# A change to a kernel

A Trainium2 kernel in Tile for eight cores. Each change is traced through the code before it is run; then its result is given, and at the end why.

## The inputs

From the reference program:

~~~python
kernel_name = 'mk_adj_resnorm_d4_adj_64_c667c9'
~~~

The reference program's inputs, by name, type and shape, before any split over the cores:

~~~text
x: bfloat16 [8, 2048, 64]
adj: bfloat16 [2048, 2048]
L0_gnn_embedding: bfloat16 [2048, 16]
L0_gnn_weight: bfloat16 [16, 3, 64, 64]
L0_gnn_bias: bfloat16 [16, 64]
L1_gnn_a: bfloat16 [128, 1]
L2_gnn_W: bfloat16 [64, 64]
L2_gnn_b: bfloat16 [64]
L3_gnn_intervention_value: bfloat16 [1, 64]
L3_gnn_W1: bfloat16 [64, 128]
L3_gnn_b1: bfloat16 [64]
L3_gnn_W2: bfloat16 [64, 64]
L3_gnn_b2: bfloat16 [64]
~~~

## The kernel

This version passes the check below.

~~~python
import concourse.bass as bass
from concourse import mybir
BF = mybir.dt.bfloat16
F32 = mybir.dt.float32
ALU = mybir.AluOpType
AF = mybir.ActivationFunctionType
AX = mybir.AxisListType
PSUM = bass.MemoryType.PSUM
GROUP = [list(range(8))]
N, C, T = 2048, 64, 16
EPS = 1e-5
TINY = 2.0 ** -100
def input_shard_spec():
    return {"x": (("core_a", "core_b", "hbm"), None, None)}
def kernel(tc, ins, outs):
    nc = tc.nc
    out = outs[0]
    V, S, P, TE = nc.vector, nc.scalar, nc.gpsimd, nc.tensor
    def mm(o, l, r, start=False, stop=True):
        TE.matmul(o, l, r, start=start, stop=stop, skip_group_check=True)
    c_, p_, w_ = (tc.tile_pool(name="const", bufs=1), tc.tile_pool(name="ps", bufs=1, space=PSUM),
                  tc.tile_pool(name="wk", bufs=1))
    with c_ as c, p_ as psum, w_ as w:
        def ps(tag, name, dt=F32):
            return psum.tile([128, 512 if dt == F32 else 1024], dt, name=name, tag=tag, bufs=2)
        S.preload_act_table_set("natural_log_exp_and_others")
        ident = c.tile([128, 128], BF, name="ident")
        V.memset(ident[:], 0.0)
        P.affine_select(out=ident[:], in_=ident[:], compare_op=ALU.not_equal, fill=1.0, base=0,
                        pattern=[[-1, 128]], channel_multiplier=1)
        AT = c.tile([128, T, N], BF, name="AT")
        xn = c.tile([128, T, C + 1], BF, name="xn", tag="n1")
        embn = c.tile([128, T, 16], BF, name="embn")
        m7 = c.tile([128, 4096], BF, name="m7", tag="M7")
        m6 = c.tile([128, 4096], BF, name="m6", tag="M6")
        w0 = m6[:, 2048:3584].rearrange("p (a b d) -> p a b d", a=8, b=3)
        wv = ins["L0_gnn_weight"].rearrange("(dp d2) k i o -> d2 i dp k o", d2=2)
        def load_AT(g):
            nc.sync.dma_start_transpose(out=AT[:, :, g * 256:(g + 1) * 256], in_=ins["adj"][g * 256:(g + 1) * 256, :])
        nc.sync.dma_start(out=embn[:], in_=ins["L0_gnn_embedding"].rearrange("(p i) d -> p i d", p=128))
        nc.sync.dma_start(out=xn[:, :, 0:C], in_=ins["x"][0].rearrange("(t p) c -> p t c", p=128))
        load_AT(0)
        for d2 in range(2):
            for k in range(3):
                nc.sync.dma_start(out=w0[d2 * 64:(d2 + 1) * 64, :, k, :], in_=wv[d2, :, :, k, :])
        for g in range(1, 8):
            load_AT(g)
        emb2 = m7[:, 2048:3072].rearrange("p (a b d) -> p a b d", a=T, b=2)
        P.memset(emb2, 0.0)
        P.memset(xn[:, :, C:C + 1], 1.0)
        b0 = c.tile([16, C], BF, name="b0")
        P.dma_start(out=b0[:], in_=ins["L0_gnn_bias"][:, :])
        acol = c.tile([64, 2], BF, name="acol")
        P.dma_start(out=acol[:], in_=ins["L1_gnn_a"].rearrange("(two c) one -> c (two one)", two=2))
        W2l = c.tile([64, C], BF, name="W2l")
        P.dma_start(out=W2l[:], in_=ins["L2_gnn_W"][:, :])
        bcol = c.tile([64, 4], BF, name="bcol")
        P.dma_start(out=bcol[:, 0:1], in_=ins["L2_gnn_b"][:].unsqueeze(1))
        P.dma_start(out=bcol[:, 1:2], in_=ins["L3_gnn_b1"][:].unsqueeze(1))
        P.dma_start(out=bcol[:, 2:3], in_=ins["L3_gnn_b2"][:].unsqueeze(1))
        P.dma_start(out=bcol[:, 3:4], in_=ins["L3_gnn_intervention_value"].rearrange("a c -> c a"))
        ivrow = c.tile([1, C], BF, name="ivrow")
        P.dma_start(out=ivrow[:], in_=ins["L3_gnn_intervention_value"][:, :])
        W1n = c.tile([64, 128], BF, name="W1n")
        P.dma_start(out=W1n[:], in_=ins["L3_gnn_W1"][:, :])
        W2n = c.tile([64, C], BF, name="W2n")
        P.dma_start(out=W2n[:], in_=ins["L3_gnn_W2"][:, :])
        sel = m7[0:64, 3072:4096].rearrange("k (a b d) -> k a b d", a=8, b=2)
        for r in range(2):
            V.tensor_copy(sel[32 * r:32 * r + 16].rearrange("k a b c -> k (a b) c"),
                          ident[32 * r:32 * r + 16, 32 * r:32 * r + 16].unsqueeze(2).to_broadcast([16, 16, C]))
        cen = c.tile([64, C], BF, name="cen")
        V.tensor_scalar(out=cen[:], in0=ident[0:64, 0:64], scalar1=1.0 / C, scalar2=None, op0=ALU.subtract)
        idup = c.tile([128, C], BF, name="idup")
        V.tensor_tensor(out=idup[:], in0=ident[:, 0:64], in1=ident[:, 64:128], op=ALU.add)
        zrow = c.tile([1, 512], BF, name="zrow")
        V.memset(zrow[:], 0.0)
        ones = c.tile([128, 128], BF, name="ones")
        V.memset(ones[:], 1.0)
        neg1 = c.tile([128, 1], F32, name="neg1")
        V.memset(neg1[:], -1.0)
        epsc = c.tile([128, 1], F32, name="epsc")
        V.memset(epsc[:], EPS)
        def zero_bank(ap):
            mm(ap, zrow[:, 0:ap.shape[0]], zrow[:, 0:ap.shape[1]], start=True, stop=False)
        for r in range(2):
            V.tensor_copy(emb2[:, :, r, 0:16], embn[:])
        embT = m7[0:64, 0:2048]
        for hh in range(2):
            pt = ps("sm", "eT", BF)
            for i in range(8):
                TE.transpose(pt[0:64, i * 128:(i + 1) * 128], emb2[:, hh * 8 + i].rearrange("p a b -> p (a b)"), ident[:])
            V.tensor_copy(embT.rearrange("k (p i) -> k i p", i=16)[:, hh * 8:(hh + 1) * 8, :],
                          pt[0:64, :].rearrange("k (i p) -> k i p", p=128))
        xd = m6[:, 0:2048].rearrange("p (a b d) -> p a b d", a=T, b=2)
        xT = c.tile([128, N], BF, name="xT", tag="A4")
        for hh in range(2):
            sl = slice(hh * 8, (hh + 1) * 8)
            V.tensor_copy(xd[:, sl], xn[:, sl, 0:C].unsqueeze(2).to_broadcast([128, 8, 2, C]))
        embq = []
        def emb_chunk(q):
            embq.append(w.tile([128, 8, 256], BF, name="embq", tag="eb", bufs=8))
            cols = slice(q * 256, (q + 1) * 256)
            for j in range(2):
                pa, pb = ps("e2", "ebA"), ps("e2", "ebB")
                for i in range(2):
                    for r, pt in enumerate((pa, pb)):
                        dp = 4 * j + 2 * r + i
                        mm(pt[:, i * 256:(i + 1) * 256], sel[32 * r:32 * r + 16, dp].rearrange("k b c -> k (b c)"),
                           embT[32 * r:32 * r + 16, cols], start=True)
                for r, pt in enumerate((pa, pb)):
                    dp = 4 * j + 2 * r
                    S.copy(embq[q][:, dp:dp + 2, :].rearrange("p a b -> p (a b)"), pt[:])
        emb_chunk(0)
        for hh in range(2):
            pt = ps("sm", "xTp", BF)
            for i in range(8):
                TE.transpose(pt[:, i * 128:(i + 1) * 128], xd[:, hh * 8 + i].rearrange("p a b -> p (a b)"), ident[:])
            V.tensor_copy(xT[:, hh * 1024:(hh + 1) * 1024], pt[:])
        emb_chunk(1)
        wc = c.tile([128, 3, 8, C], BF, name="wc")
        for k in (0, 1, 2):
            wf = w.tile([128, 8, C], F32, name="wf", tag="z", bufs=2)
            if k == 0:
                V.tensor_tensor(out=wf[:], in0=w0[:, :, 0, :], in1=w0[:, :, 2, :], op=ALU.subtract)
            else:
                V.tensor_scalar(out=wf[:], in0=w0[:, :, k, :], scalar1=float(k), scalar2=None, op0=ALU.mult)
            wm = w.tile([128, 8], F32, name="wm", tag="ss", bufs=2)
            V.tensor_reduce(out=wm[:], in_=wf[:], op=ALU.add, axis=AX.X)
            V.tensor_scalar(out=wm[:], in0=wm[:], scalar1=1.0 / C, scalar2=None, op0=ALU.mult)
            V.tensor_tensor(out=wc[:, k], in0=wf[:], in1=wm[:].unsqueeze(2).to_broadcast([128, 8, C]), op=ALU.subtract)
        bm = c.tile([16, 1], F32, name="bm")
        V.tensor_reduce(out=bm[:], in_=b0[:], op=ALU.add, axis=AX.X)
        V.tensor_scalar(out=bm[:], in0=bm[:], scalar1=1.0 / C, scalar2=None, op0=ALU.mult)
        b0c = c.tile([16, C], BF, name="b0c")
        V.tensor_scalar(out=b0c[:], in0=b0[:], scalar1=bm[:], scalar2=None, op0=ALU.subtract)
        def small(name, lhsT, rhs, rows=128):
            pt = ps("sm", name)
            mm(pt[0:rows, 0:rhs.shape[1]], lhsT, rhs, start=True)
            sb = c.tile([rows, rhs.shape[1]], BF, name=name + "s")
            V.tensor_copy(sb[:], pt[0:rows, 0:rhs.shape[1]])
            return sb
        def dupcols(name, src):
            t = c.tile([64, 2, C], BF, name=name)
            V.tensor_copy(t[:], src.unsqueeze(1).to_broadcast([64, 2, C]))
            return t[:].rearrange("k a b -> k (a b)")
        def small_matrices():
            W2ld = dupcols("W2ld", W2l[:])
            W2nd = dupcols("W2nd", W2n[:])
            bb = c.tile([64, 2, 128], BF, name="bb")
            V.tensor_copy(bb[:, 0, :], bcol[:, 0:1].to_broadcast([64, 128]))
            V.tensor_copy(bb[:, 1, :], bcol[:, 2:3].to_broadcast([64, 128]))
            L2W = small("L2W", W2ld, cen[:])
            L2b = small("L2b", bb[:, 0, :], cen[:])
            L3W2 = small("L3W2", W2nd, cen[:])
            L3b2 = small("L3b2", bb[:, 1, :], cen[:])
            W1T = []
            for k in range(2):
                pt = ps("sm", "w1t", BF)
                for h in range(2):
                    TE.transpose(pt[h * 64:(h + 1) * 64, 0:64], W1n[:, k * 64:(k + 1) * 64], ident[0:64, 0:64])
                sb = c.tile([128, C], BF, name=f"W1T{k}")
                V.tensor_copy(sb[:], pt[:, 0:64])
                W1T.append(sb)
            Um = small("Um", W2nd, W1T[0][0:64, :])
            Vm = small("Vm", W2nd, W1T[1][0:64, :])
            gb = small("gb", bb[:, 1, :], W1T[1][0:64, :])
            b1c = c.tile([128, 2], F32, name="b1c")
            w1ad = dupcols("w1ad", W1T[0][0:64, :])
            iddup = dupcols("iddup", ident[0:64, 0:64])
            pt = ps("sm", "b1p")
            mm(pt[:, 0:1], iddup, bcol[:, 1:2], start=True)
            mm(pt[:, 1:2], iddup, bcol[:, 1:2], start=True, stop=False)
            mm(pt[:, 1:2], w1ad, bcol[:, 2:3])
            V.tensor_copy(b1c[:], pt[:, 0:2])
            a1b = c.tile([64, 128], BF, name="a1b")
            V.tensor_copy(a1b[:], acol[:, 0:1].to_broadcast([64, 128]))
            return L2W, L2b, L3W2, L3b2, W1T, Um, Vm, gb, b1c, a1b
        R0 = [ps("r", "R0") for _ in range(2)]
        T2 = [ps("t2", "T2") for _ in range(2)]
        for t_ in R0 + T2:
            zero_bank(t_[:])
        def r_slot(t):
            return R0[t // 8][:, (t % 8) * 64:(t % 8 + 1) * 64]
        def z_chunk(k, src, q, eng, tag):
            z = w.tile([128, 8, 256], BF, name="z" + tag, tag=tag, bufs=2)
            eng.tensor_tensor(out=z[:], in0=embq[q][:], in1=src.unsqueeze(1).to_broadcast([128, 8, 256]), op=ALU.mult)
            for i in range(2):
                for dp in range(8):
                    mm(r_slot(q * 2 + i), z[:, dp, i * 128:(i + 1) * 128], wc[:, k, dp, :])
        for t in range(T):
            mm(r_slot(t), xT[0:64, t * 128:(t + 1) * 128], cen[:])
            mm(r_slot(t), embT[0:16, t * 128:(t + 1) * 128], b0c[:])
        MT = []
        T1 = c.tile([128, T, 2, C], BF, name="T1d", tag="T1d")
        rsum = c.tile([128, T], F32, name="rsum")
        def t2_pair(p, m):
            for h in range(2):
                q = 2 * p + h
                mm(T2[p // 2][h * 64:(h + 1) * 64, (p % 2) * 256:(p % 2 + 1) * 256], T1[:, m, 0, :],
                   AT[:, m, q * 256:(q + 1) * 256])
        def z0(q, eng):
            z_chunk(0, xT[:, q * 256:(q + 1) * 256], q, eng, "z0" if eng is P else "z")
        for q in range(8):
            pt = ps("sm", "t1p")
            for i in range(2):
                t = 2 * q + i
                for m in range(T):
                    mm(pt[:, i * 65:(i + 1) * 65], AT[:, m, t * 128:(t + 1) * 128], xn[:, m, :],
                       start=(m == 0), stop=(m == T - 1))
            pv = pt[:, 0:130].rearrange("p (a b) -> p a b", b=65)
            S.copy(T1[:, 2 * q:2 * q + 2], pv[:, :, 0:C].unsqueeze(2).to_broadcast([128, 2, 2, C]))
            V.tensor_copy(rsum[:, 2 * q:2 * q + 2].unsqueeze(2), pv[:, :, C:C + 1])
            if q < 6:
                emb_chunk(q + 2)
            t1T = w.tile([128, 256], BF, name="t1T", tag="tt", bufs=4)
            pt = ps("sm", "t1Tp", BF)
            for i in range(2):
                TE.transpose(pt[:, i * 128:(i + 1) * 128], T1[:, 2 * q + i].rearrange("p a b -> p (a b)"), ident[:])
            V.tensor_copy(t1T[:], pt[:, 0:256])
            if q % 2:
                p = q // 2
                for m in range(4 * p):
                    t2_pair(p, m)
                for pp_ in range(p + 1):
                    for m in range(4 * p, 4 * p + 4):
                        t2_pair(pp_, m)
            z_chunk(1, t1T[:], q, V, "z")
            z0(q, V if q in (0, 1) else P)
            MT.append(c.tile([128, T, 256], BF, name="MT", tag=f"M{q}"))
            V.tensor_scalar(out=MT[q][:], in0=AT[:, :, q * 256:(q + 1) * 256],
                            scalar1=0.5, scalar2=None, op0=ALU.is_gt)
            if q == 1:
                L2W, L2b, L3W2, L3b2, W1T, Um, Vm, gb, b1c, a1b = small_matrices()
        def rstd(cen_sq, n, name):
            ss = w.tile([128, 8], F32, name=name + "s", tag="ss", bufs=2)
            V.tensor_reduce(out=ss[:, 0:n], in_=cen_sq, op=ALU.add, axis=AX.X)
            rs = w.tile([128, 8], F32, name=name + "r", tag="rs", bufs=2)
            S.activation(rs[:, 0:n], ss[:, 0:n], AF.Ln, scale=1.0 / C, bias=epsc[:])
            S.activation(rs[:, 0:n], rs[:, 0:n], AF.Exp, scale=-0.5)
            return rs[:, 0:n].unsqueeze(2).to_broadcast([128, n, C])
        def ln(dst, r, name):
            sq = w.tile([128, 4, C], F32, name=name + "q", tag="f", bufs=4)
            S.activation(sq[:].rearrange("p a b -> p (a b)"), r, AF.Square)
            V.tensor_tensor(out=dst, in0=r.rearrange("p (a b) -> p a b", b=C), in1=rstd(sq[:], 4, name), op=ALU.mult)
        h1 = c.tile([128, T, C], BF, name="h1")
        G = c.tile([128, N], BF, name="G", tag="A4")
        H = c.tile([128, T], F32, name="H")
        E2 = c.tile([128, T], F32, name="E2")
        Eh = c.tile([128, T, C + 1], BF, name="Eh", tag="n1")
        for p in range(4):
            for h in range(2):
                t2T = w.tile([128, 256], BF, name="t2T", tag="tt", bufs=4)
                src = T2[p // 2][h * 64:(h + 1) * 64, (p % 2) * 256:(p % 2 + 1) * 256]
                S.copy(t2T[0:64, :], src)
                S.copy(t2T[64:128, :], src)
                q = 2 * p + h
                z_chunk(2, t2T[:], q, P if q in (1, 4) else V, "z0" if q in (1, 4) else "z")
            sl, cs = slice(4 * p, 4 * p + 4), slice(p * 512, (p + 1) * 512)
            ln(h1[:, sl], R0[p // 2][:, (p % 2) * 256:(p % 2 + 1) * 256], "l0")
            h1T = w.tile([64, 512], BF, name="h1T", tag="h1T", bufs=2)
            pt = ps("sm", "h1Tp", BF)
            for i in range(4):
                TE.transpose(pt[0:64, i * 128:(i + 1) * 128], h1[:, 4 * p + i, :], ident[:])
            S.copy(h1T[:], pt[0:64, 0:512])
            pt = ps("sm", "s1p")
            mm(pt[:], a1b[:], h1T[:], start=True)
            S.activation(G[:, cs], pt[:], AF.Exp, scale=-0.8)
            s2 = ps("sm", "s2p")
            for i in range(4):
                t = 4 * p + i
                mm(s2[:, i:i + 1], h1T[:, i * 128:(i + 1) * 128], acol[:, 1:2], start=True)
            S.activation(H[:, sl], s2[:, 0:4], AF.Exp, scale=-0.8)
            S.activation(E2[:, sl], s2[:, 0:4], AF.Exp)
            P.tensor_tensor(out=Eh[:, sl, 0:C], in0=h1[:, sl], in1=E2[:, sl].unsqueeze(2).to_broadcast([128, 4, C]), op=ALU.mult)
            P.tensor_copy(Eh[:, sl, C:C + 1], E2[:, sl].unsqueeze(2))
        hsd = c.tile([1, 4, C + 1], BF, name="hsd")
        V.memset(hsd[:], N * TINY)
        POOL_U = ({1, 4}, {1, 4})
        ACT_U = ({0, 2, 3, 5, 6}, {0, 2, 3, 6})
        def l1_post(o, q):
            sl = slice(4 * q, 4 * q + 4)
            o = o[:, 0:260].rearrange("p (a b) -> p a b", b=C + 1)
            bc = lambda a: a.unsqueeze(2).to_broadcast([128, 4, C])
            rd = w.tile([128, 4], F32, name="rd", tag="rd", bufs=2)
            V.reciprocal(out=rd[:], in_=o[:, :, C])
            u = w.tile([128, 4, C], F32, name="u", tag="f", bufs=4)
            V.tensor_tensor(out=u[:], in0=o[:, :, 0:C], in1=bc(rd[:]), op=ALU.mult)
            e = w.tile([128, 4, C], F32, name="e", tag="f", bufs=4)
            S.activation(e[:], u[:], AF.Exp)
            V.scalar_tensor_tensor(out=e[:], in0=e[:], scalar=1.0, in1=h1[:, sl, :], op0=ALU.min, op1=ALU.add)
            V.scalar_tensor_tensor(out=u[:], in0=u[:], scalar=0.0, in1=e[:], op0=ALU.max, op1=ALU.add)
            mu = w.tile([128, 4], F32, name="mu", tag="mu", bufs=2)
            V.tensor_reduce(out=mu[:], in_=u[:], op=ALU.add, axis=AX.X)
            V.tensor_scalar(out=mu[:], in0=mu[:], scalar1=1.0 / C, scalar2=None, op0=ALU.mult)
            V.tensor_tensor(out=u[:], in0=u[:], in1=bc(mu[:]), op=ALU.subtract)
            S.activation(e[:], u[:], AF.Square)
            V.tensor_tensor(out=h2[:, sl, :], in0=u[:], in1=rstd(e[:], 4, "l1"), op=ALU.mult)
            P.tensor_tensor(out=h2b[:, sl, :], in0=h2[:, sl, :], in1=L2b[:].unsqueeze(1).to_broadcast([128, 4, C]), op=ALU.add)
        for hf in range(2):
            O = [ps("e2" if hf else "t2", "O") for _ in range(2)]
            for o in O:
                zero_bank(o[:, 0:260])
            for jp in range(8):
                act, eng = jp in ACT_U[hf], (P if jp in POOL_U[hf] else V)
                pm = w.tile([128, 2, 1024], BF, name="pm", tag="eb", bufs=8)
                pp = w.tile([128, 2, 1024], BF, name="pp", tag="z0" if jp % 2 else "z", bufs=2)
                g = G[:, hf * 1024:(hf + 1) * 1024]
                for jj in range(2):
                    j = 2 * jp + jj
                    if act:
                        S.activation(pm[:, jj, :], g, AF.Relu, scale=H[:, j:j + 1], bias=neg1[:])
                    else:
                        V.tensor_scalar(out=pm[:, jj, :], in0=g, scalar1=H[:, j:j + 1], scalar2=1.0, op0=ALU.mult, op1=ALU.max)
                for q in range(4):
                    eng.tensor_tensor(out=pp[:, :, q * 256:(q + 1) * 256], in0=pm[:, :, q * 256:(q + 1) * 256],
                                      in1=MT[hf * 4 + q][:, 2 * jp:2 * jp + 2, :], op=ALU.mult)
                for jj in range(2):
                    j = 2 * jp + jj
                    for t in range(8):
                        slot = O[t // 4][:, (t % 4) * 65:(t % 4 + 1) * 65]
                        if act:
                            mm(slot, MT[hf * 4 + t // 2][:, j, (t % 2) * 128:(t % 2 + 1) * 128], Eh[:, j, :])
                        mm(slot, pp[:, jj, t * 128:(t + 1) * 128], Eh[:, j, :])
            if hf == 0:
                hs = ps("sm", "hs")
                for t in range(T):
                    mm(hs[0:1, 0:C], ones[:, 0:1], h1[:, t, :], start=(t == 0), stop=(t == T - 1))
                S.activation(hsd[:, :, 0:C], hs[0:1, 0:C].unsqueeze(1).to_broadcast([1, 4, C]), AF.Copy, scale=TINY)
            for i in range(2):
                mm(O[i][:, 0:260], ones[0:1, :], hsd[:].rearrange("k a b -> k (a b)"))
            if hf == 0:
                m0 = c.tile([128, 2, T, C], BF, name="m0", tag="M0")
                h2, h2b = m0[:, 0], m0[:, 1]
            for i in range(2):
                l1_post(O[i], hf * 2 + i)
        rdeg = c.tile([128, T], F32, name="rdeg")
        V.tensor_scalar(out=rdeg[:], in0=rsum[:], scalar1=1.0, scalar2=None, op0=ALU.add)
        V.reciprocal(out=rdeg[:], in_=rdeg[:])
        rdb = c.tile([128, 1024], BF, name="rdb", tag="T1d")
        for b in range(2):
            pt = ps("sm", "rdp")
            for t in range(8 * b, 8 * b + 8):
                h, i = (t // 4) % 2, t % 4
                dg = w.tile([128, 128], BF, name="dg", tag="dg", bufs=2)
                P.tensor_scalar(out=dg[:], in0=ident[:], scalar1=rdeg[:, t:t + 1], scalar2=1.0, op0=ALU.mult, op1=ALU.mult)
                mm(pt[h * 64:(h + 1) * 64, i * 128:(i + 1) * 128], ones[:, 0:64], dg[:], start=True)
            S.copy(rdb[:, b * 512:(b + 1) * 512], pt[:])
        def apply_A(acc, src, ms, b, start=False):
            for m in ms:
                for h in range(2):
                    q = 2 * b + h
                    mm(acc[b][h * 64:(h + 1) * 64, :], src[m], AT[:, m, q * 512:(q + 1) * 512], start=(start and m == ms[0]))
        LO, HI = list(range(8)), list(range(8, 16))
        acc = [ps("r", "l2a") for _ in range(2)]
        h2l = [h2[:, m, :] for m in range(T)]
        def add_self(b):
            for i in range(4):
                for h in range(2):
                    mm(acc[b][h * 64:(h + 1) * 64, i * 128:(i + 1) * 128], h2[:, 8 * b + 4 * h + i, :], ident[:])
        apply_A(acc, h2l, LO, 0, True)
        apply_A(acc, h2l, LO, 1, True)
        add_self(0)
        m1 = c.tile([128, 4, 1024], BF, name="m1", tag="M1")
        agT, h3T, v0T = m1[:, 0], m1[:, 1], m1[:, 2]
        h3 = m1[:, 3].rearrange("p (a b) -> p a b", b=C)
        v00 = c.tile([128, C], BF, name="v00")
        for b in range(2):
            apply_A(acc, h2l, HI, b)
            if b:
                add_self(1)
            cs = slice(b * 512, (b + 1) * 512)
            for hc in range(2):
                ch = slice(b * 512 + hc * 256, b * 512 + (hc + 1) * 256)
                V.tensor_tensor(out=agT[:, ch], in0=acc[b][:, hc * 256:(hc + 1) * 256], in1=rdb[:, ch], op=ALU.mult)
            tp = ps("e2", "h3Tp", BF)
            for h in range(2):
                q = 2 * b + h
                rq = ps("sm", "rq")
                mm(rq[:, 0:256], ident[:], h2b[:, 4 * q:4 * q + 4, :].rearrange("p a b -> p (a b)"), start=True, stop=False)
                for i in range(4):
                    mm(rq[:, i * 64:(i + 1) * 64], agT[h * 64:(h + 1) * 64, b * 512 + i * 128:b * 512 + (i + 1) * 128],
                       L2W[h * 64:(h + 1) * 64, :])
                ln(h3[:, 4 * q:4 * q + 4, :], rq[:, 0:256], "l2")
                for i in range(4):
                    TE.transpose(tp[h * 64:(h + 1) * 64, i * 128:(i + 1) * 128], h3[:, 4 * q + i, :], ident[:])
                if q == 0:
                    P.tensor_copy(v00[:], h3[:, 0, :])
                    P.tensor_copy(v00[0:1, :], ivrow[:])
            S.copy(h3T[:, cs], tp[:, 0:512])
            P.tensor_copy(v0T[:, cs], h3T[:, cs])
            if b == 0:
                P.tensor_copy(v0T[0:64, 0:1], bcol[:, 3:4])
        pk = c.tile([128, 4, 1024], BF, name="pk", tag="M2")
        eT, hT = pk[:, 0, :], pk[:, 1, :]
        acc = [ps("t2", "ea") for _ in range(2)]
        v0l = [v00[:]] + [h3[:, m, :] for m in range(1, T)]
        apply_A(acc, v0l, LO, 0, True)
        apply_A(acc, v0l, LO, 1, True)
        def g_half(g, hT, b):
            for h in range(2):
                q = 2 * b + h
                gp = ps("sm", "gp")
                for i in range(4):
                    mm(gp[:, i * 64:(i + 1) * 64], hT[h * 64:(h + 1) * 64, b * 512 + i * 128:b * 512 + (i + 1) * 128],
                       Vm[h * 64:(h + 1) * 64, :], start=True)
                V.tensor_tensor(out=g[:, q * 4:(q + 1) * 4, :], in0=gp[:, 0:256].rearrange("p (a b) -> p a b", b=C),
                                in1=gb[:].unsqueeze(1).to_broadcast([128, 4, C]), op=ALU.add)
        m3 = c.tile([128, 4, 1024], BF, name="m3", tag="M3")
        g = m3[:, 0].rearrange("p (a b) -> p a b", b=C)
        for b in range(2):
            cs = slice(b * 512, (b + 1) * 512)
            apply_A(acc, v0l, HI, b)
            S.copy(eT[:, cs], acc[b][:])
            pre = ps("r", "pre1")
            for h in range(2):
                hs_ = slice(h * 64, (h + 1) * 64)
                mm(pre[hs_, :], W1T[0][hs_, :], v0T[hs_, cs], start=True, stop=False)
                mm(pre[hs_, :], W1T[1][hs_, :], eT[hs_, cs])
            S.activation(hT[:, cs], pre[:], AF.Relu, bias=b1c[:, 0:1])
            g_half(g, hT, b)
        for step in range(2):
            acc = [ps("e2" if step else "r", "sa") for _ in range(2)]
            hTn = pk[:, 2 + step, :]
            gl = [g[:, m, :] for m in range(T)]
            gn = m3[:, 1].rearrange("p (a b) -> p a b", b=C) if step == 0 else None
            for b in range(2):
                cs = slice(b * 512, (b + 1) * 512)
                for h in range(2):
                    hs_ = slice(h * 64, (h + 1) * 64)
                    mm(acc[b][hs_, :], Um[hs_, :], hT[hs_, cs], start=True, stop=False)
            apply_A(acc, gl, LO, 0)
            apply_A(acc, gl, LO, 1)
            for b in range(2):
                cs = slice(b * 512, (b + 1) * 512)
                apply_A(acc, gl, HI, b)
                S.activation(hTn[:, cs], acc[b][:], AF.Relu, bias=b1c[:, 1:2])
                if gn is not None:
                    g_half(gn, hTn, b)
            hT, g = hTn, gn
        for b in range(2):
            y = m3[:, 2 + b, 0:512].rearrange("p (q i c) -> p q i c", q=2, i=4)
            every = c.tile([128, 8, 512], BF, name="every", tag=f"M{4 + b}")
            for h in range(2):
                hs_ = slice(h * 64, (h + 1) * 64)
                rq = ps("sm", "rqf")
                mm(rq[:, 0:256], ident[:], L3b2[:].unsqueeze(1).to_broadcast([128, 4, C]), start=True, stop=False)
                for i in range(4):
                    cols = slice(b * 512 + i, (b + 1) * 512, 4)
                    o = rq[:, i * 64:(i + 1) * 64]
                    mm(o, h3T[hs_, cols], idup[hs_, :])
                    mm(o, hT[hs_, cols], L3W2[hs_, :])
                ln(y[:, h], rq[:, 0:256], "lf")
            with tc.collective(replica_groups=GROUP, shared_outs=[every[:]], sems=1) as cc:
                (recv,) = cc.sems
                inc = cc.remote_dma_broadcast_einops(every[:], y.rearrange("p q i c -> p (q i c)"), remote_sem=recv,
                                                     repeat="R p f -> S p R f")
                cc.wait_inc(recv, inc, acquire=[every[:]])
            for bt in range(8):
                nc.sync.dma_start(
                    out=out[bt, b * 1024:(b + 1) * 1024, :].rearrange("(q p i) c -> p q (i c)", q=2, p=128),
                    in_=every[:, bt, :].rearrange("p (q f) -> p q f", q=2))
~~~

## The check

Each version is built for the chip and then run in the instruction-level simulator with its race detector on. The run must end, and the outputs must be finite and agree with the reference within bounds. A version can fail by a data race, a semaphore race, a deadlock, NaN or inf, wrong values, a read of memory that it has not written, or a refusal by the build. The simulator fills memory that was never written with NaN and refuses most reads of bytes that still belong to an earlier tile. Tile gives a tile its slot at its first write; tiles of one tag take their slots in the order in which the code first writes them, while other ready work may be reordered; a deadlock over slots is found when the kernel is built.

## Change 1, to the kernel above

~~~diff
--- before.py
+++ after.py
@@ -23,31 +23,34 @@
     with c_ as c, p_ as psum, w_ as w:
         def ps(tag, name, dt=F32):
             return psum.tile([128, 512 if dt == F32 else 1024], dt, name=name, tag=tag, bufs=2)
+        AT = c.tile([128, T, N], BF, name="AT")
+        xn = c.tile([128, T, C + 1], BF, name="xn", tag="n1")
+        embn = c.tile([128, T, 16], BF, name="embn")
+        mc = c.tile([128, 8192], BF, name="mc", tag="MC")
+        embT = mc[0:64, 0:2048]
+        emb2 = mc[:, 2048:3072].rearrange("p (a b d) -> p a b d", a=T, b=2)
+        sel = mc[0:64, 3072:4096].rearrange("k (a b d) -> k a b d", a=8, b=2)
+        xd = mc[:, 4096:6144].rearrange("p (a b d) -> p a b d", a=T, b=2)
+        w0 = mc[:, 6144:7680].rearrange("p (a b d) -> p a b d", a=8, b=3)
+        wv = ins["L0_gnn_weight"].rearrange("(dp d2) k i o -> d2 i dp k o", d2=2)
+        order = tc.manual_schedule()
+        order.__enter__()
+        def load_AT(g):
+            nc.sync.dma_start_transpose(out=AT[:, :, g * 256:(g + 1) * 256], in_=ins["adj"][g * 256:(g + 1) * 256, :])
+        nc.sync.dma_start(out=embn[:], in_=ins["L0_gnn_embedding"].rearrange("(p i) d -> p i d", p=128))
+        nc.sync.dma_start(out=xn[:, :, 0:C], in_=ins["x"][0].rearrange("(t p) c -> p t c", p=128))
+        load_AT(0)
+        for k in (1, 0, 2):
+            for d2 in range(2):
+                nc.sync.dma_start(out=w0[d2 * 64:(d2 + 1) * 64, :, k, :], in_=wv[d2, :, :, k, :])
+        for g in range(1, 8):
+            load_AT(g)
         S.preload_act_table_set("natural_log_exp_and_others")
         ident = c.tile([128, 128], BF, name="ident")
         V.memset(ident[:], 0.0)
         P.affine_select(out=ident[:], in_=ident[:], compare_op=ALU.not_equal, fill=1.0, base=0,
                         pattern=[[-1, 128]], channel_multiplier=1)
-        AT = c.tile([128, T, N], BF, name="AT")
-        xn = c.tile([128, T, C + 1], BF, name="xn", tag="n1")
-        embn = c.tile([128, T, 16], BF, name="embn")
-        m7 = c.tile([128, 4096], BF, name="m7", tag="M7")
-        m6 = c.tile([128, 4096], BF, name="m6", tag="M6")
-        w0 = m6[:, 2048:3584].rearrange("p (a b d) -> p a b d", a=8, b=3)
-        wv = ins["L0_gnn_weight"].rearrange("(dp d2) k i o -> d2 i dp k o", d2=2)
-        def load_AT(g):
-            nc.sync.dma_start_transpose(out=AT[:, :, g * 256:(g + 1) * 256], in_=ins["adj"][g * 256:(g + 1) * 256, :])
-        nc.sync.dma_start(out=embn[:], in_=ins["L0_gnn_embedding"].rearrange("(p i) d -> p i d", p=128))
-        nc.sync.dma_start(out=xn[:, :, 0:C], in_=ins["x"][0].rearrange("(t p) c -> p t c", p=128))
-        load_AT(0)
-        for d2 in range(2):
-            for k in range(3):
-                nc.sync.dma_start(out=w0[d2 * 64:(d2 + 1) * 64, :, k, :], in_=wv[d2, :, :, k, :])
-        for g in range(1, 8):
-            load_AT(g)
-        emb2 = m7[:, 2048:3072].rearrange("p (a b d) -> p a b d", a=T, b=2)
-        P.memset(emb2, 0.0)
-        P.memset(xn[:, :, C:C + 1], 1.0)
+        V.memset(emb2, 0.0)
         b0 = c.tile([16, C], BF, name="b0")
         P.dma_start(out=b0[:], in_=ins["L0_gnn_bias"][:, :])
         acol = c.tile([64, 2], BF, name="acol")
@@ -65,14 +68,6 @@
         P.dma_start(out=W1n[:], in_=ins["L3_gnn_W1"][:, :])
         W2n = c.tile([64, C], BF, name="W2n")
         P.dma_start(out=W2n[:], in_=ins["L3_gnn_W2"][:, :])
-        sel = m7[0:64, 3072:4096].rearrange("k (a b d) -> k a b d", a=8, b=2)
-        for r in range(2):
-            V.tensor_copy(sel[32 * r:32 * r + 16].rearrange("k a b c -> k (a b) c"),
-                          ident[32 * r:32 * r + 16, 32 * r:32 * r + 16].unsqueeze(2).to_broadcast([16, 16, C]))
-        cen = c.tile([64, C], BF, name="cen")
-        V.tensor_scalar(out=cen[:], in0=ident[0:64, 0:64], scalar1=1.0 / C, scalar2=None, op0=ALU.subtract)
-        idup = c.tile([128, C], BF, name="idup")
-        V.tensor_tensor(out=idup[:], in0=ident[:, 0:64], in1=ident[:, 64:128], op=ALU.add)
         zrow = c.tile([1, 512], BF, name="zrow")
         V.memset(zrow[:], 0.0)
         ones = c.tile([128, 128], BF, name="ones")
@@ -81,22 +76,32 @@
         V.memset(neg1[:], -1.0)
         epsc = c.tile([128, 1], F32, name="epsc")
         V.memset(epsc[:], EPS)
+        hsd = c.tile([1, 4, C + 1], BF, name="hsd")
+        V.memset(hsd[:], N * TINY)
+        cen = c.tile([64, C], BF, name="cen")
+        V.tensor_scalar(out=cen[:], in0=ident[0:64, 0:64], scalar1=1.0 / C, scalar2=None, op0=ALU.subtract)
         def zero_bank(ap):
             mm(ap, zrow[:, 0:ap.shape[0]], zrow[:, 0:ap.shape[1]], start=True, stop=False)
+        R0 = [ps("r", "R0") for _ in range(2)]
+        T2 = [ps("t2", "T2") for _ in range(2)]
+        for t_ in R0 + T2:
+            zero_bank(t_[:])
         for r in range(2):
             V.tensor_copy(emb2[:, :, r, 0:16], embn[:])
-        embT = m7[0:64, 0:2048]
+        for r in range(2):
+            V.tensor_copy(sel[32 * r:32 * r + 16].rearrange("k a b c -> k (a b) c"),
+                          ident[32 * r:32 * r + 16, 32 * r:32 * r + 16].unsqueeze(2).to_broadcast([16, 16, C]))
         for hh in range(2):
             pt = ps("sm", "eT", BF)
             for i in range(8):
                 TE.transpose(pt[0:64, i * 128:(i + 1) * 128], emb2[:, hh * 8 + i].rearrange("p a b -> p (a b)"), ident[:])
-            V.tensor_copy(embT.rearrange("k (p i) -> k i p", i=16)[:, hh * 8:(hh + 1) * 8, :],
-                          pt[0:64, :].rearrange("k (i p) -> k i p", p=128))
-        xd = m6[:, 0:2048].rearrange("p (a b d) -> p a b d", a=T, b=2)
+            (S.copy if hh else V.tensor_copy)(embT.rearrange("k (p i) -> k i p", i=16)[:, hh * 8:(hh + 1) * 8, :],
+                                              pt[0:64, :].rearrange("k (i p) -> k i p", p=128))
         xT = c.tile([128, N], BF, name="xT", tag="A4")
         for hh in range(2):
             sl = slice(hh * 8, (hh + 1) * 8)
             V.tensor_copy(xd[:, sl], xn[:, sl, 0:C].unsqueeze(2).to_broadcast([128, 8, 2, C]))
+        V.memset(xn[:, :, C:C + 1], 1.0)
         embq = []
         def emb_chunk(q):
             embq.append(w.tile([128, 8, 256], BF, name="embq", tag="eb", bufs=8))
@@ -119,7 +124,7 @@
             V.tensor_copy(xT[:, hh * 1024:(hh + 1) * 1024], pt[:])
         emb_chunk(1)
         wc = c.tile([128, 3, 8, C], BF, name="wc")
-        for k in (0, 1, 2):
+        def weights(k):
             wf = w.tile([128, 8, C], F32, name="wf", tag="z", bufs=2)
             if k == 0:
                 V.tensor_tensor(out=wf[:], in0=w0[:, :, 0, :], in1=w0[:, :, 2, :], op=ALU.subtract)
@@ -129,78 +134,83 @@
             V.tensor_reduce(out=wm[:], in_=wf[:], op=ALU.add, axis=AX.X)
             V.tensor_scalar(out=wm[:], in0=wm[:], scalar1=1.0 / C, scalar2=None, op0=ALU.mult)
             V.tensor_tensor(out=wc[:, k], in0=wf[:], in1=wm[:].unsqueeze(2).to_broadcast([128, 8, C]), op=ALU.subtract)
+        def r_slot(t):
+            return R0[t // 8][:, (t % 8) * 64:(t % 8 + 1) * 64]
+        def z_mul(src, q, eng):
+            tag = "z0" if eng is P else "z"
+            z = w.tile([128, 8, 256], BF, name="z" + tag, tag=tag, bufs=2)
+            eng.tensor_tensor(out=z[:], in0=embq[q][:], in1=src.unsqueeze(1).to_broadcast([128, 8, 256]), op=ALU.mult)
+            return z
+        def z_mm(z, k, q):
+            for i in range(2):
+                for dp in range(8):
+                    mm(r_slot(q * 2 + i), z[:, dp, i * 128:(i + 1) * 128], wc[:, k, dp, :])
+        def z0(q, eng):
+            return z_mul(xT[:, q * 256:(q + 1) * 256], q, eng)
+        T1 = c.tile([128, T, 2, C], BF, name="T1d", tag="T1d")
+        rsum = c.tile([128, T], F32, name="rsum")
+        MT = [c.tile([128, T, 1024], BF, name="MA", tag="MA"), c.tile([128, T, 512], BF, name="MB", tag="MB"), None]
+        def mask(q):
+            lo = q * 256
+            if q == 6:
+                MT[2] = c.tile([128, T, 512], BF, name="MCm", tag="MC")
+            dst = MT[0][:, :, lo:lo + 256] if q < 4 else MT[q // 2 - 1][:, :, (q % 2) * 256:(q % 2 + 1) * 256]
+            V.tensor_scalar(out=dst, in0=AT[:, :, lo:lo + 256], scalar1=0.5, scalar2=None, op0=ALU.is_gt)
+        def t2_pair(p, m):
+            for h in range(2):
+                q = 2 * p + h
+                mm(T2[p // 2][h * 64:(h + 1) * 64, (p % 2) * 256:(p % 2 + 1) * 256], T1[:, m, 0, :],
+                   AT[:, m, q * 256:(q + 1) * 256])
+        def dupcols(name, src):
+            t = c.tile([64, 2, C], BF, name=name)
+            V.tensor_copy(t[:], src.unsqueeze(1).to_broadcast([64, 2, C]))
+            return t[:].rearrange("k a b -> k (a b)")
+        sm = {}
+        def small_a():
+            W2ld = dupcols("W2ld", W2l[:])
+            sm["W2nd"] = dupcols("W2nd", W2n[:])
+            bb = c.tile([64, 2, 128], BF, name="bb")
+            V.tensor_copy(bb[:, 0, :], bcol[:, 0:1].to_broadcast([64, 128]))
+            V.tensor_copy(bb[:, 1, :], bcol[:, 2:3].to_broadcast([64, 128]))
+            sm["bb"] = bb
+            sm["iddup"] = dupcols("iddup", ident[0:64, 0:64])
+            sm["a1b"] = c.tile([64, 128], BF, name="a1b")
+            V.tensor_copy(sm["a1b"][:], acol[:, 0:1].to_broadcast([64, 128]))
+            sm["idup"] = c.tile([128, C], BF, name="idup")
+            V.tensor_tensor(out=sm["idup"][:], in0=ident[:, 0:64], in1=ident[:, 64:128], op=ALU.add)
+            pt = ps("sm", "sa")
+            for i, l in enumerate((W2ld, bb[:, 0, :], sm["W2nd"], bb[:, 1, :])):
+                mm(pt[:, i * 64:(i + 1) * 64], l, cen[:], start=True)
+            sa = c.tile([128, 4, C], BF, name="sma")
+            V.tensor_copy(sa[:].rearrange("p a b -> p (a b)"), pt[:, 0:256])
+            sm["a"] = sa
+            pt = ps("sm", "w1t", BF)
+            for k in range(2):
+                for h in range(2):
+                    TE.transpose(pt[h * 64:(h + 1) * 64, k * 64:(k + 1) * 64], W1n[:, k * 64:(k + 1) * 64], ident[0:64, 0:64])
+            sm["W1T"] = c.tile([128, 2, C], BF, name="W1T")
+            V.tensor_copy(sm["W1T"][:].rearrange("p a b -> p (a b)"), pt[:, 0:128])
+            sm["w1ad"] = dupcols("w1ad", sm["W1T"][0:64, 0, :])
+        def small_b():
+            W1T, bb, W2nd = sm["W1T"], sm["bb"], sm["W2nd"]
+            pt = ps("sm", "sb")
+            mm(pt[:, 0:128], W2nd, W1T[0:64].rearrange("p a b -> p (a b)"), start=True)
+            mm(pt[:, 128:192], bb[:, 1, :], W1T[0:64, 1, :], start=True)
+            mm(pt[:, 192:193], sm["iddup"], bcol[:, 1:2], start=True)
+            mm(pt[:, 193:194], sm["iddup"], bcol[:, 1:2], start=True, stop=False)
+            mm(pt[:, 193:194], sm["w1ad"], bcol[:, 2:3])
+            sb = c.tile([128, 3, C], BF, name="smb")
+            V.tensor_copy(sb[:].rearrange("p a b -> p (a b)"), pt[:, 0:192])
+            sm["b"] = sb
+            sm["b1c"] = c.tile([128, 2], F32, name="b1c")
+            V.tensor_copy(sm["b1c"][:], pt[:, 192:194])
         bm = c.tile([16, 1], F32, name="bm")
         V.tensor_reduce(out=bm[:], in_=b0[:], op=ALU.add, axis=AX.X)
         V.tensor_scalar(out=bm[:], in0=bm[:], scalar1=1.0 / C, scalar2=None, op0=ALU.mult)
         b0c = c.tile([16, C], BF, name="b0c")
         V.tensor_scalar(out=b0c[:], in0=b0[:], scalar1=bm[:], scalar2=None, op0=ALU.subtract)
-        def small(name, lhsT, rhs, rows=128):
-            pt = ps("sm", name)
-            mm(pt[0:rows, 0:rhs.shape[1]], lhsT, rhs, start=True)
-            sb = c.tile([rows, rhs.shape[1]], BF, name=name + "s")
-            V.tensor_copy(sb[:], pt[0:rows, 0:rhs.shape[1]])
-            return sb
-        def dupcols(name, src):
-            t = c.tile([64, 2, C], BF, name=name)
-            V.tensor_copy(t[:], src.unsqueeze(1).to_broadcast([64, 2, C]))
-            return t[:].rearrange("k a b -> k (a b)")
-        def small_matrices():
-            W2ld = dupcols("W2ld", W2l[:])
-            W2nd = dupcols("W2nd", W2n[:])
-            bb = c.tile([64, 2, 128], BF, name="bb")
-            V.tensor_copy(bb[:, 0, :], bcol[:, 0:1].to_broadcast([64, 128]))
-            V.tensor_copy(bb[:, 1, :], bcol[:, 2:3].to_broadcast([64, 128]))
-            L2W = small("L2W", W2ld, cen[:])
-            L2b = small("L2b", bb[:, 0, :], cen[:])
-            L3W2 = small("L3W2", W2nd, cen[:])
-            L3b2 = small("L3b2", bb[:, 1, :], cen[:])
-            W1T = []
-            for k in range(2):
-                pt = ps("sm", "w1t", BF)
-                for h in range(2):
-                    TE.transpose(pt[h * 64:(h + 1) * 64, 0:64], W1n[:, k * 64:(k + 1) * 64], ident[0:64, 0:64])
-                sb = c.tile([128, C], BF, name=f"W1T{k}")
-                V.tensor_copy(sb[:], pt[:, 0:64])
-                W1T.append(sb)
-            Um = small("Um", W2nd, W1T[0][0:64, :])
-            Vm = small("Vm", W2nd, W1T[1][0:64, :])
-            gb = small("gb", bb[:, 1, :], W1T[1][0:64, :])
-            b1c = c.tile([128, 2], F32, name="b1c")
-            w1ad = dupcols("w1ad", W1T[0][0:64, :])
-            iddup = dupcols("iddup", ident[0:64, 0:64])
-            pt = ps("sm", "b1p")
-            mm(pt[:, 0:1], iddup, bcol[:, 1:2], start=True)
-            mm(pt[:, 1:2], iddup, bcol[:, 1:2], start=True, stop=False)
-            mm(pt[:, 1:2], w1ad, bcol[:, 2:3])
-            V.tensor_copy(b1c[:], pt[:, 0:2])
-            a1b = c.tile([64, 128], BF, name="a1b")
-            V.tensor_copy(a1b[:], acol[:, 0:1].to_broadcast([64, 128]))
-            return L2W, L2b, L3W2, L3b2, W1T, Um, Vm, gb, b1c, a1b
-        R0 = [ps("r", "R0") for _ in range(2)]
-        T2 = [ps("t2", "T2") for _ in range(2)]
-        for t_ in R0 + T2:
-            zero_bank(t_[:])
-        def r_slot(t):
-            return R0[t // 8][:, (t % 8) * 64:(t % 8 + 1) * 64]
-        def z_chunk(k, src, q, eng, tag):
-            z = w.tile([128, 8, 256], BF, name="z" + tag, tag=tag, bufs=2)
-            eng.tensor_tensor(out=z[:], in0=embq[q][:], in1=src.unsqueeze(1).to_broadcast([128, 8, 256]), op=ALU.mult)
-            for i in range(2):
-                for dp in range(8):
-                    mm(r_slot(q * 2 + i), z[:, dp, i * 128:(i + 1) * 128], wc[:, k, dp, :])
-        for t in range(T):
-            mm(r_slot(t), xT[0:64, t * 128:(t + 1) * 128], cen[:])
-            mm(r_slot(t), embT[0:16, t * 128:(t + 1) * 128], b0c[:])
-        MT = []
-        T1 = c.tile([128, T, 2, C], BF, name="T1d", tag="T1d")
-        rsum = c.tile([128, T], F32, name="rsum")
-        def t2_pair(p, m):
-            for h in range(2):
-                q = 2 * p + h
-                mm(T2[p // 2][h * 64:(h + 1) * 64, (p % 2) * 256:(p % 2 + 1) * 256], T1[:, m, 0, :],
-                   AT[:, m, q * 256:(q + 1) * 256])
-        def z0(q, eng):
-            z_chunk(0, xT[:, q * 256:(q + 1) * 256], q, eng, "z0" if eng is P else "z")
+        zz = {0: z0(0, V)}
+        pend = []
         for q in range(8):
             pt = ps("sm", "t1p")
             for i in range(2):
@@ -211,27 +221,52 @@
             pv = pt[:, 0:130].rearrange("p (a b) -> p a b", b=65)
             S.copy(T1[:, 2 * q:2 * q + 2], pv[:, :, 0:C].unsqueeze(2).to_broadcast([128, 2, 2, C]))
             V.tensor_copy(rsum[:, 2 * q:2 * q + 2].unsqueeze(2), pv[:, :, C:C + 1])
-            if q < 6:
-                emb_chunk(q + 2)
+            p = q // 2
+            if q % 2:
+                for m in range(4 * p):
+                    t2_pair(p, m)
+            for a_ in pend:
+                z_mm(*a_)
+            pend = []
+            if q == 0:
+                for t in range(T):
+                    mm(r_slot(t), xT[0:64, t * 128:(t + 1) * 128], cen[:])
+                    mm(r_slot(t), embT[0:16, t * 128:(t + 1) * 128], b0c[:])
             t1T = w.tile([128, 256], BF, name="t1T", tag="tt", bufs=4)
             pt = ps("sm", "t1Tp", BF)
             for i in range(2):
                 TE.transpose(pt[:, i * 128:(i + 1) * 128], T1[:, 2 * q + i].rearrange("p a b -> p (a b)"), ident[:])
             V.tensor_copy(t1T[:], pt[:, 0:256])
             if q % 2:
-                p = q // 2
-                for m in range(4 * p):
-                    t2_pair(p, m)
                 for pp_ in range(p + 1):
                     for m in range(4 * p, 4 * p + 4):
                         t2_pair(pp_, m)
-            z_chunk(1, t1T[:], q, V, "z")
-            z0(q, V if q in (0, 1) else P)
-            MT.append(c.tile([128, T, 256], BF, name="MT", tag=f"M{q}"))
-            V.tensor_scalar(out=MT[q][:], in0=AT[:, :, q * 256:(q + 1) * 256],
-                            scalar1=0.5, scalar2=None, op0=ALU.is_gt)
+            if q < 6:
+                emb_chunk(q + 2)
+                zz[q + 2] = z0(q + 2, P)
+            z = z_mul(t1T[:], q, V)
+            pend.append((z, 1, q))
+            if q == 0:
+                weights(1)
+                weights(0)
+                pend.append((zz[0], 0, 0))
             if q == 1:
-                L2W, L2b, L3W2, L3b2, W1T, Um, Vm, gb, b1c, a1b = small_matrices()
+                pend.append((z0(1, V), 0, 1))
+                weights(2)
+            if 2 <= q < 6:
+                pend.append((zz[q], 0, q))
+            if q == 3:
+                small_a()
+            if q == 4:
+                small_b()
+            if q == 1:
+                mask(0)
+            if q >= 1:
+                mask(q)
+        L2W, L2b, L3W2, L3b2 = (sm["a"][:, i, :] for i in range(4))
+        W1T = [sm["W1T"][:, k, :] for k in range(2)]
+        Um, Vm, gb = (sm["b"][:, i, :] for i in range(3))
+        b1c, a1b, idup = sm["b1c"], sm["a1b"], sm["idup"]
         def rstd(cen_sq, n, name):
             ss = w.tile([128, 8], F32, name=name + "s", tag="ss", bufs=2)
             V.tensor_reduce(out=ss[:, 0:n], in_=cen_sq, op=ALU.add, axis=AX.X)
@@ -248,6 +283,9 @@
         H = c.tile([128, T], F32, name="H")
         E2 = c.tile([128, T], F32, name="E2")
         Eh = c.tile([128, T, C + 1], BF, name="Eh", tag="n1")
+        order.__exit__(None, None, None)
+        for a_ in pend + [(zz[6], 0, 6), (zz[7], 0, 7)]:
+            z_mm(*a_)
         for p in range(4):
             for h in range(2):
                 t2T = w.tile([128, 256], BF, name="t2T", tag="tt", bufs=4)
@@ -255,7 +293,7 @@
                 S.copy(t2T[0:64, :], src)
                 S.copy(t2T[64:128, :], src)
                 q = 2 * p + h
-                z_chunk(2, t2T[:], q, P if q in (1, 4) else V, "z0" if q in (1, 4) else "z")
+                z_mm(z_mul(t2T[:], q, P if q == 3 else V), 2, q)
             sl, cs = slice(4 * p, 4 * p + 4), slice(p * 512, (p + 1) * 512)
             ln(h1[:, sl], R0[p // 2][:, (p % 2) * 256:(p % 2 + 1) * 256], "l0")
             h1T = w.tile([64, 512], BF, name="h1T", tag="h1T", bufs=2)
@@ -274,8 +312,6 @@
             S.activation(E2[:, sl], s2[:, 0:4], AF.Exp)
             P.tensor_tensor(out=Eh[:, sl, 0:C], in0=h1[:, sl], in1=E2[:, sl].unsqueeze(2).to_broadcast([128, 4, C]), op=ALU.mult)
             P.tensor_copy(Eh[:, sl, C:C + 1], E2[:, sl].unsqueeze(2))
-        hsd = c.tile([1, 4, C + 1], BF, name="hsd")
-        V.memset(hsd[:], N * TINY)
         POOL_U = ({1, 4}, {1, 4})
         ACT_U = ({0, 2, 3, 5, 6}, {0, 2, 3, 6})
         def l1_post(o, q):
@@ -296,7 +332,7 @@
             V.tensor_tensor(out=u[:], in0=u[:], in1=bc(mu[:]), op=ALU.subtract)
             S.activation(e[:], u[:], AF.Square)
             V.tensor_tensor(out=h2[:, sl, :], in0=u[:], in1=rstd(e[:], 4, "l1"), op=ALU.mult)
-            P.tensor_tensor(out=h2b[:, sl, :], in0=h2[:, sl, :], in1=L2b[:].unsqueeze(1).to_broadcast([128, 4, C]), op=ALU.add)
+            P.tensor_tensor(out=h2b[:, sl, :], in0=h2[:, sl, :], in1=L2b.unsqueeze(1).to_broadcast([128, 4, C]), op=ALU.add)
         for hf in range(2):
             O = [ps("e2" if hf else "t2", "O") for _ in range(2)]
             for o in O:
@@ -312,15 +348,15 @@
                         S.activation(pm[:, jj, :], g, AF.Relu, scale=H[:, j:j + 1], bias=neg1[:])
                     else:
                         V.tensor_scalar(out=pm[:, jj, :], in0=g, scalar1=H[:, j:j + 1], scalar2=1.0, op0=ALU.mult, op1=ALU.max)
-                for q in range(4):
-                    eng.tensor_tensor(out=pp[:, :, q * 256:(q + 1) * 256], in0=pm[:, :, q * 256:(q + 1) * 256],
-                                      in1=MT[hf * 4 + q][:, 2 * jp:2 * jp + 2, :], op=ALU.mult)
+                for M, lo, hi in ([(MT[0], 0, 1024)], [(MT[1], 0, 512), (MT[2], 512, 1024)])[hf]:
+                    eng.tensor_tensor(out=pp[:, :, lo:hi], in0=pm[:, :, lo:hi], in1=M[:, 2 * jp:2 * jp + 2, :], op=ALU.mult)
                 for jj in range(2):
                     j = 2 * jp + jj
                     for t in range(8):
                         slot = O[t // 4][:, (t % 4) * 65:(t % 4 + 1) * 65]
                         if act:
-                            mm(slot, MT[hf * 4 + t // 2][:, j, (t % 2) * 128:(t % 2 + 1) * 128], Eh[:, j, :])
+                            M = MT[0][:, j, t * 128:(t + 1) * 128] if hf == 0 else MT[1 + t // 4][:, j, (t % 4) * 128:(t % 4 + 1) * 128]
+                            mm(slot, M, Eh[:, j, :])
                         mm(slot, pp[:, jj, t * 128:(t + 1) * 128], Eh[:, j, :])
             if hf == 0:
                 hs = ps("sm", "hs")
@@ -330,8 +366,8 @@
             for i in range(2):
                 mm(O[i][:, 0:260], ones[0:1, :], hsd[:].rearrange("k a b -> k (a b)"))
             if hf == 0:
-                m0 = c.tile([128, 2, T, C], BF, name="m0", tag="M0")
-                h2, h2b = m0[:, 0], m0[:, 1]
+                late = c.tile([128, 14, T, C], BF, name="late", tag="MA")
+                h2, h2b = late[:, 0], late[:, 1]
             for i in range(2):
                 l1_post(O[i], hf * 2 + i)
         rdeg = c.tile([128, T], F32, name="rdeg")
@@ -361,9 +397,9 @@
         apply_A(acc, h2l, LO, 0, True)
         apply_A(acc, h2l, LO, 1, True)
         add_self(0)
-        m1 = c.tile([128, 4, 1024], BF, name="m1", tag="M1")
-        agT, h3T, v0T = m1[:, 0], m1[:, 1], m1[:, 2]
-        h3 = m1[:, 3].rearrange("p (a b) -> p a b", b=C)
+        flat = lambda k: late[:, k].rearrange("p a b -> p (a b)")
+        agT, h3T, v0T = flat(2), flat(3), flat(4)
+        h3 = late[:, 5]
         v00 = c.tile([128, C], BF, name="v00")
         for b in range(2):
             apply_A(acc, h2l, HI, b)
@@ -391,8 +427,7 @@
             P.tensor_copy(v0T[:, cs], h3T[:, cs])
             if b == 0:
                 P.tensor_copy(v0T[0:64, 0:1], bcol[:, 3:4])
-        pk = c.tile([128, 4, 1024], BF, name="pk", tag="M2")
-        eT, hT = pk[:, 0, :], pk[:, 1, :]
+        eT, hT = flat(6), flat(7)
         acc = [ps("t2", "ea") for _ in range(2)]
         v0l = [v00[:]] + [h3[:, m, :] for m in range(1, T)]
         apply_A(acc, v0l, LO, 0, True)
@@ -405,9 +440,8 @@
                     mm(gp[:, i * 64:(i + 1) * 64], hT[h * 64:(h + 1) * 64, b * 512 + i * 128:b * 512 + (i + 1) * 128],
                        Vm[h * 64:(h + 1) * 64, :], start=True)
                 V.tensor_tensor(out=g[:, q * 4:(q + 1) * 4, :], in0=gp[:, 0:256].rearrange("p (a b) -> p a b", b=C),
-                                in1=gb[:].unsqueeze(1).to_broadcast([128, 4, C]), op=ALU.add)
-        m3 = c.tile([128, 4, 1024], BF, name="m3", tag="M3")
-        g = m3[:, 0].rearrange("p (a b) -> p a b", b=C)
+                                in1=gb.unsqueeze(1).to_broadcast([128, 4, C]), op=ALU.add)
+        g = late[:, 10]
         for b in range(2):
             cs = slice(b * 512, (b + 1) * 512)
             apply_A(acc, v0l, HI, b)
@@ -421,9 +455,9 @@
             g_half(g, hT, b)
         for step in range(2):
             acc = [ps("e2" if step else "r", "sa") for _ in range(2)]
-            hTn = pk[:, 2 + step, :]
+            hTn = flat(8 + step)
             gl = [g[:, m, :] for m in range(T)]
-            gn = m3[:, 1].rearrange("p (a b) -> p a b", b=C) if step == 0 else None
+            gn = late[:, 11] if step == 0 else None
             for b in range(2):
                 cs = slice(b * 512, (b + 1) * 512)
                 for h in range(2):
@@ -439,12 +473,12 @@
                     g_half(gn, hTn, b)
             hT, g = hTn, gn
         for b in range(2):
-            y = m3[:, 2 + b, 0:512].rearrange("p (q i c) -> p q i c", q=2, i=4)
-            every = c.tile([128, 8, 512], BF, name="every", tag=f"M{4 + b}")
+            y = flat(12 + b)[:, 0:512].rearrange("p (q i c) -> p q i c", q=2, i=4)
+            every = c.tile([128, 8, 512], BF, name="every", tag="MC" if b else "MB")
             for h in range(2):
                 hs_ = slice(h * 64, (h + 1) * 64)
                 rq = ps("sm", "rqf")
-                mm(rq[:, 0:256], ident[:], L3b2[:].unsqueeze(1).to_broadcast([128, 4, C]), start=True, stop=False)
+                mm(rq[:, 0:256], ident[:], L3b2.unsqueeze(1).to_broadcast([128, 4, C]), start=True, stop=False)
                 for i in range(4):
                     cols = slice(b * 512 + i, (b + 1) * 512, 4)
                     o = rq[:, i * 64:(i + 1) * 64]
~~~

### Trace

1. Hunks in order.
   - Setup: M6/M7 become one `mc` (tag MC, 8192 BF). `order = tc.manual_schedule()` opens before the loads. Weight loads run k = 1, 0, 2. The emb2 memset moves from P to V, and the `xn` ones memset moves later, also to V.
   - Constants: `hsd` moves up, `cen` moves down behind `epsc`, `idup` goes into `small_a`, and the R0/T2 zeroing and `sel` copies are reordered. The second embT copy goes to S.
   - `for k in (0, 1, 2)` becomes `weights(k)`, called later; `wf` keeps tag "z", bufs=2.
   - `z_chunk` splits into `z_mul` and `z_mm`, with a `pend` list. MT becomes MA/MB/MC. Small matrices are batched into `small_a` and `small_b`.
   - Main loop is reordered: `zz[0]` before it, `weights(1)`, `weights(0)` at q=0, `weights(2)` at q=1, masks delayed.
   - After the loop: aliases, `order.__exit__`, leftover `z_mm`, `z_mul` in the t2 loop.
   - L1 reads MA/MB/MC; m0, m1, pk, m3 become slices of `late` (tag MA); `every` uses MB and MC.

2. Space. Before: M0 to M7, each 8 KiB per partition, 64 KiB. After: MA is 16·1024·2 = 32 KiB, MB 16 KiB, MC 16 KiB, again 64 KiB. `late` is 14·16·64·2 = 28 KiB and fits MA. Growth is small elsewhere.

3. Slices of `mc`: embT 0–2047, emb2 2048–3071, sel 3072–4095, xd 4096–6143, w0 6144–7679. None overlap. Does `mask(6)`'s new MC tile wait on readers that come later? The last readers of `mc` of each kind are `emb_chunk(7)` at q=5, `weights(2)` at q=1, the b0c matmuls at q=0 and earlier transposes. All precede `mask(6)` at q=6, so this waits on nothing later.

4. First reads under new names. The `xn` ones column is written by `V.memset(xn[:, :, C:C + 1], 1.0)` before the first `xn[:, m, :]` matmul. The emb2 memset precedes the emb2 copies in V's text, and Tile tracks the overlap. `idup` is set in `small_a` at q=3 and read at the end. `sm["a"]` holds L2W, L2b, L3W2, L3b2 in the order of its four matmuls; `sm["b"]` has Um, Vm from columns 0–127 and gb from 128–191. These agree with the unpacking. Each matmul there finishes its own columns before another start in the bank, and the pair at column 193 is adjacent, so clearing written-bits harms no open sum.

5. The moved mask. At q=1 `mask(0)` then `mask(1)` run, after which one mask runs per q through 7. MA gets 0–3, MB 4–5, MC 6–7, and L1 reads MT[0] for hf=0 and MT[1]/MT[2] halves for hf=1. Column offsets agree: `(t % 4) * 128` within 512.

6. Tag "z" now, by first writes in text order. `z_mul` picks `tag = "z0" if eng is P else "z"`.
   - First write: `zz = {0: z0(0, V)}`; V, so tag "z", slot 0.
   - q=0: `zz[2]` goes on P, tag "z0", a different tag.
   - Second write: `z = z_mul(t1T[:], q, V)`; tag "z", slot 1, recorded by `pend.append((z, 1, q))`.
   - Third: `weights(1)`, whose `wf = w.tile([128, 8, C], F32, name="wf", tag="z", bufs=2)` needs a slot. Both are held.
   - Fourth: `weights(0)`, another `wf`.

   Who frees slot 0 before `wf` of k=1?

7. The only reader of `zz[0]` is `z_mm(zz[0], 0, 0)`, which is appended to `pend` after `weights(0)` is traced. It is issued at q=1 in `for a_ in pend: z_mm(*a_)`. Its right operand is `wc[:, k, dp, :]` with k=0, so it waits for the last line of `weights(0)`, `V.tensor_tensor(out=wc[:, k], ...)`.
   The only reader of slot 1 is `z_mm(z, 1, 0)`, whose operand is `wc[:, 1]`, written by `weights(1)`.

8. Follow the waits.
   - `wf` for k=1 (`V.tensor_scalar(out=wf[:], ...)`) waits for a slot of "z".
   - Slot 0 frees only after matmuls reading `wc[:, 0]`; that comes from `weights(0)`, whose `wf` is first written after that of k=1 in the same tag.
   - Slot 1 frees only after matmuls reading `wc[:, 1]`, produced from the very `wf` that is waiting.

   Each slot's release therefore depends on `weights(1)` getting a slot. The cycle is in data dependencies and tag order, so it holds even if other ready work were reordered. VectorE's order is also fixed by `tc.manual_schedule()`, so nothing later on V in that region slips past.

9. Does the smaller size of `wf` escape this? It is 8·64·4 = 2048 bytes against the z tile's 8·256·2 = 4096. A tag shares `bufs` slots sized to its largest tile, so `wf` takes a whole slot. In the passing code all three `wf` are written before any z tile, and each is last read by the `wc` subtract directly after it, so no such cycle existed.

10. Could z's matmuls read `wc` as an earlier, unwritten version and so not wait? Those `z_mm` calls are traced at q=1, after both `weights` calls, so they take a true read-after-write dependency on `wc`.

11. Remaining "z" use. At q=1 the tiles are z(1), that of `z0(1, V)`, then `wf` of k=2. Its slot comes from `z_mm(z, 1, 1)` at q=2, which reads `wc[:, 1]` and not k=2. PE reaches it through t1p of q=2, whose "sm" slot was drained by S and V work earlier in text. This place alone closes; the q=0 place does not.

12. Tag "z0": `zz[4]` at q=2 needs `zz[2]`, consumed by PE at q=3 with `wc[:, 0]`; P alone waits there meanwhile, and PE's q=3 z_mm does not need P. No cycle appears from the printed lines.

13. Weighing: space, operands and first writes show no earlier refusal. The certain fault is the two-slot "z" tag at q=0, with `zz[0]` and z(0) holding both slots while `weights(1)` asks for a third and the release of both depends on its getting one. The forecast is a deadlock over slots, found while the kernel is being built, ahead of any numeric outcome.

Verdict before the run: it deadlocks (chance of passing: 4 in 100).

### Result

The version deadlocked.

~~~text
concourse.bass_interp.DeadlockException: Deadlock detected!
Tile O_1479 (needed by I-1481, InstMatmult from kernel.py::20) is waiting for a slot of tag 't2' of pool 'ps' (bufs=2); all of that tag's slots are held by T2_163, T2_164.
Tile wf_356 (needed by I-357, InstTensorScalarPtr from kernel.py::132) is waiting for a slot of tag 'z' of pool 'wk' (bufs=2); all of that tag's slots are held by zz_261, zz_354.
If the tiles on a line above must be live at the same time, raise bufs= for their tag or give some of them another tag.
Core 0, ins I-359, InstTensorReduce from kernel.py::134 deadlocked waiting for instruction I-357, InstTensorScalarPtr from kernel.py::132 to complete in instruction I-359
Core 0, ins I-360, InstTensorScalarPtr from kernel.py::135 deadlocked waiting for instruction I-359, InstTensorReduce from kernel.py::134 to complete in instruction I-360
Core 0, ins I-361, InstTensorTensor from kernel.py::136 deadlocked waiting for instruction I-357, InstTensorScalarPtr from kernel.py::132 to complete in instruction I-361
Core 0, ins I-361, InstTensorTensor from kernel.py::136 deadlocked waiting for instruction I-360, InstTensorScalarPtr from kernel.py::135 to complete in instruction I-361
Core 0, ins I-363, InstTensorTensor from kernel.py::130 deadlocked waiting for instruction I-357, InstTensorScalarPtr from kernel.py::132 to start in instruction I-363
Core 0, ins I-363, InstTensorTensor from kernel.py::130 deadlocked waiting for instruction I-361, InstTensorTensor from kernel.py::136 to start in instruction I-363
Core 0, ins I-365, InstTensorReduce from kernel.py::134 deadlocked waiting for instruction I-363, InstTensorTensor from kernel.py::130 to complete in instruction I-365
Core 0, ins I-365, InstTensorReduce from kernel.py::134 deadlocked waiting for instruction I-359, InstTensorReduce from kernel.py::134 to start in instruction I-365
[cut]
~~~

## Trying a fix

Steps 6 to 8 found this: `wf_356`, the tile of `weights(1)`, waits for tag `z`, whose two slots `zz_261` (`zz[0]`) and `zz_354` (z of q=0) hold. `O_1479`, waiting behind `T2_163` and `T2_164`, follows from that stall. A repair must write both weights first.

~~~diff
--- before.py
+++ after.py
@@ -210,4 +210,6 @@
         b0c = c.tile([16, C], BF, name="b0c")
         V.tensor_scalar(out=b0c[:], in0=b0[:], scalar1=bm[:], scalar2=None, op0=ALU.subtract)
+        weights(1)
+        weights(0)
         zz = {0: z0(0, V)}
         pend = []
@@ -248,6 +250,4 @@
             pend.append((z, 1, q))
             if q == 0:
-                weights(1)
-                weights(0)
                 pend.append((zz[0], 0, 0))
             if q == 1:
~~~

Both `wf` tiles now take the two `z` slots first and are released by VectorE's own subtracts, so `zz[0]` and z of q=0 follow freely and their matmuls find `wc` written. No space is added. `weights(2)` still waits for a `z` slot, but the q=2 matmuls that free it read only `wc[:, 1]` and `wc[:, 0]`. The remaining risk is a fault past the first stall, in the untested later order or values. Chance of passing: 84 in 100.

The patched version passed the check.

The pass confirms that writing both weights first cures the fault, and that `weights(2)` closes where it stands; the patched version was not run on a chip. "A repair must write both weights first" is too strong: the message itself offers more slots or another tag, which no run tested. Given up is the later place of both weights: VectorE now waits for their loads before `zz[0]`.

## Why change 1 failed

The deciding rule is Tile's: a slot comes at first write, first writes of one tag keep text order, and a smaller tile takes a whole slot of its tag. When every slot of a tag is held, and each holder's last reader needs the result of a tile waiting in that tag, no slot can be released. Before the change, all three `wf` tiles were written and read before any z tile, which kept the tag clear.

On a chip. The build stops while the instructions are being ordered, so no program exists and nothing reaches a chip.

The trace in hindsight. The forecast of the trace was right. Steps 6 to 8 decided it: the waiting `wf` and its two holders are what the message prints, and the code gives the holders' readers in `pend` and the `wc` operands those readers need.

Step 11 agrees with the text: `pend` is emptied before `z_mul` at q=1, so the slots of z(0) and `zz[0]` can go to z(1) and the tile of `z0(1, V)`, and the `wf` of k=2 waits for a matmul of q=2 that reads no `wc[:, 2]`. The failing run stopped before that place. The patched version leaves `weights(2)` there and passes, which bears the step out.

The message also settles the doubt of step 9: `wf`, though smaller, takes a whole slot.

To carry over. When a change delays the readers of tiles in a small rotating tag, or moves a first write in it, list that tag's first writes in text order, scratch tiles included. At each write that finds all slots held, check that at least one holder's readers can finish without that tile or any tile behind it in the tag.
